# A change to a kernel

A Trainium2 kernel in raw Bass. Each change is traced through the code before it is run; then its result is given, and at the end why.

## The inputs

The reference program's inputs, by name, type and shape:

~~~text
x: int32 [8, 512]
L0_tok_W: float32 [8000, 192]
L0_attn_time_decay: float32 [192]
L0_attn_time_first: float32 [192]
L0_attn_time_mix_k: float32 [1, 1, 192]
L0_attn_time_mix_v: float32 [1, 1, 192]
L0_attn_time_mix_r: float32 [1, 1, 192]
L0_attn_Wk: float32 [192, 192]
L0_attn_Wv: float32 [192, 192]
L0_attn_Wr: float32 [192, 192]
L0_attn_Wo: float32 [192, 192]
L0_ffn_w_router: float32 [4, 192]
L0_ffn_gamma1: float32 [192]
L0_ffn_beta1: float32 [192]
L0_ffn_w1: float32 [1344, 192]
L0_ffn_b1: float32 [1344]
L0_ffn_w2: float32 [384, 960]
L0_ffn_b2: float32 [384]
L1_attn_ln1_w: float32 [192]
L1_attn_ln1_b: float32 [192]
L1_attn_ln2_w: float32 [192]
L1_attn_ln2_b: float32 [192]
L1_attn_in_proj_w: float32 [902, 192]
L1_attn_conv_w: float32 [512, 4]
L1_attn_conv_b: float32 [512]
L1_attn_dt_bias: float32 [6]
L1_attn_A_log: float32 [6]
L1_attn_D_skip: float32 [6]
L1_attn_ssm_norm_w: float32 [384]
L1_attn_out_proj_w: float32 [192, 384]
L1_attn_fc1_w: float32 [768, 192]
L1_attn_fc2_w: float32 [192, 384]
L1_ffn_Wr: float32 [192, 8]
L1_ffn_w1: float32 [8, 192, 768]
L1_ffn_w3: float32 [8, 192, 768]
L1_ffn_w2: float32 [8, 768, 192]
L1_ffn_s1: float32 [192, 768]
L1_ffn_s3: float32 [192, 768]
L1_ffn_s2: float32 [768, 192]
~~~

## The kernel

This version passes the check below. Parts that the changes do not touch are left out, as marked.

~~~python
from contextlib import ExitStack, contextmanager
import concourse.bass as bass
from concourse import mybir
ALU = mybir.AluOpType
ACT = mybir.ActivationFunctionType
F32 = mybir.dt.float32
BF16 = mybir.dt.bfloat16
I32 = mybir.dt.int32
AX_X = mybir.AxisListType.X
P = 128
C = 192
CH = C // 2
B, T = 8, 512
N = B * T
NB = N // P
# ... lines 16 to 23 left out
class Kit:
# ... lines 25 to 42 left out
    def pool_dma_sem(self, name):
        return self.whole.enter_context(self.nc.semaphore(name))
# ... lines 45 to 56 left out
def setup_constants(kit):
    nc = kit.nc
    sb = tile_maker(nc, kit.ctx)
    kit.h = sb("h", [P, NB, C])
    kit.ident = sb("ident", [P, P])
    kit.ident16 = sb("ident16", [P, P], BF16)
    kit.minus_half = sb("minus_half", [P, 8])
    kit.passed = kit.pool_dma_sem("passed")
# ... lines 65 to 124 left out
def embed_and_route(kit, a, x1, bands, dealt, moe, work, spare):
    nc = kit.nc
    R = B * EXPERTS0
    with kit.phase() as ctx:
        sb, ps = tile_maker(nc, ctx), psum_maker(nc, ctx)
        tokens = sb("tokens", [P, NB], I32)
        tok_f = sb("tok_f", [P, NB])
        in_vocab = sb("in_vocab", [P, NB])
        tok_tmp = sb("tok_tmp", [P, NB])
        row_of = sb("row_of", [P, NB], I32)
# ... lines 135 to 158 left out
        probs = sb("probs", [P, NB, EXPERTS0])
        peak = sb("peak", [P, NB])
        mass = sb("mass", [P, NB])
# ... lines 162 to 175 left out
        zeros = x1[:, :, :].rearrange("p b c -> p (b c)")[:, NB * C - CAP * CX // P:]
# ... lines 177 to 180 left out
        ones, same, before = (away[:, 0, i * P:(i + 1) * P] for i in range(3))
# ... lines 182 to 196 left out
        rows_in = [kit.pool_dma_sem(f"a_rows_in{n}") for n in range(PAIRSEQ)]
# ... lines 198 to 1294 left out
def state_space_block(kit, a, ssm):
    nc = kit.nc
    with kit.phase() as ctx:
# ... lines 1298 to 1307 left out
        past = sb("past", [P, P])
# ... lines 1309 to 1386 left out
        def _(pool):
# ... lines 1388 to 1390 left out
            def make():
# ... lines 1392 to 1396 left out
                pool.affine_select(out=past[:, :], in_=ones[:, :], compare_op=ALU.is_ge, fill=0.0, base=-1,
# ... lines 1398 to 1634 left out
        def _(pe):
# ... lines 1636 to 1683 left out
            def running_sums(t):
# ... lines 1685 to 1691 left out
                pe.matmul(bank(key)[:, R:2 * R], past[:, :], flat, start=True, stop=True)
# ... lines 1693 to 1984 left out
def past(eng, sem, n):
    if n > 0:
        eng.wait_ge(sem, n)
def experts_tower(kit, a, dealt, out, out_rows):
    nc = kit.nc
    with kit.phase() as ctx:
        sb, ps = tile_maker(nc, ctx), psum_maker(nc, ctx)
        V = [P, NB, E8]
        x1 = sb("e_x1", [P, NB, CX])
        xT = sb("e_xT", [P, B, 2, T])
        wr = sb("wr", [P, 2, E8])
        s13 = sb("e_s13", [P, 3, INNER])
        s2 = sb("e_s2", [P, IT, C])
        stats = sb("e_stats", [P, 2, J, 6])
        mv = sb("e_mv", [P, 2, J, 2])
        var_eps = sb("e_var_eps", [P, 2, J])
        rstd = sb("e_rstd", [P, 2, J])
        gate = sb("e_gate", [P, 2, T])
        f = sb("e_f", [P, FR, T])
        tag = sb("r_tag", [P, NB], I32)
        weight = sb("weight", [P, 2, NB])
        slot = sb("slot", [P, 2, NB], I32)
        logits, probs, probs2 = sb("logits", V), sb("r_probs", V), sb("r_probs2", V)
        mark8, rank8, score = sb("r_mark8", V), sb("r_rank8", V), sb("r_score", V)
        hot = [sb("r_hot0", V), sb("r_hot1", V)]
        order = sb("order", [P, E8])
        peak = sb("r_peak", [P, 2, NB])
        mass = sb("r_mass", [P, NB])
        slot_f = sb("slot_f", [P, 2, NB])
        rows = sb("r_rows", [P, 2, P])
        mark = sb("r_mark", [P, 2, P])
        mark3 = sb("r_mark3", [P, 3, 2 * P])
        tie = sb("r_tie", [P, 2, P])
        rank = sb("r_rank", [P, 2, P])
        ones = sb("r_ones", [P, P])
        same = sb("same", [P, P])
        before = sb("before", [P, P])
        hotT = sb("hotT", [E8, P])
        first_i = sb("first_i", [E8, 1], I32)
        first_f = sb("first_f", [E8, 1])
        first_slot = sb("first_slot", [P, 1])
        bits = sb("r_bits", [P, 1], I32)
        cand = sb("r_cand", [P, 3], I32)
        next3 = sb("r_next3", [P, 3], I32)
        three = sb("r_three", [P, QUARTS, 3], I32)
        add = sb("r_add", [P, 1], I32)
        above = sb("r_above", [P, 1])
        reach = sb("r_reach", [P, 3])
        count3 = sb("r_count3", [P, 3])
        count = sb("r_count", [P, 1])
        room = sb("r_room", [P, 1])
        offset = sb("r_offset", [P, 2])
        w13e = sb("m_w13", [P, 2, 3, INNER])
        w2e = sb("m_w2", [P, 2, IT, C])
        xe = sb("m_x", [P, 2, CB, CX])
        xeT = sb("m_xT", [P, 2, 2, CT])
        w_of = sb("m_w_of", [P, 2, CB])
        row_of = sb("m_row_of", [P, 2, CB], I32)
        o = sb("m_o", [P, 2, CB, C])
        ps_ts = ps("e_ps_ts", [P, 2, T])
        ps_g = ps("e_ps_g", [P, 2, T])
        ps_u = ps("e_ps_u", [P, 2, T])
        ps_o = ps("e_ps_o", [P, 2, T])
        ps_t = ps_ts[:, 0, :].rearrange("p (c n) -> p c n", c=2)
        ps_l = ps_ts[:, 1, 0:B * J * E8]
        ps_r = ps_ts[:, 1, 0:2 * P].rearrange("p (a b) -> p a b", a=2)
        ps_k = ps_ts[:, 1, 2 * P:2 * P + 8]
        ps_c = ps_o[:, 1, 0:P + 1]
        fe = f[:, :, :].rearrange("p m n -> p (m n)")[:, 0:2 * IT * CT].rearrange("p (k m n) -> p k m n", k=2, m=IT)
        gate_e = gate[:, :, :].rearrange("p b (k n) -> p b k n", k=2)
        ps_te = ps_ts[:, :, :].rearrange("p b (c n) -> p b c n", c=2)
        ps_ge = ps_g[:, :, :].rearrange("p b (k n) -> p b k n", k=2)
        ps_ue = ps_u[:, :, :].rearrange("p b (k n) -> p b k n", k=2)
        ps_oe = ps_o[:, :, :].rearrange("p b (r n) -> p b r n", r=CB)
        wr_in, s_in, var_ready, rstd_ready, xn_ready, dup_ready, xT_psum, xT_ready, logit_psum = kit.sems(
            "e_wr_in e_s_in e_var_ready e_rstd_ready e_xn_ready e_dup_ready e_xT_psum e_xT_ready e_logit_psum")
        g_psum, g_ready, u_psum, f_ready, o_psum, h_done, out_set = kit.sems(
            "e_g_psum e_g_ready e_u_psum e_f_ready e_o_psum e_h_done e_out_set")
        made, made_f, same_psum, same_ready, before_ready, shifted, exp_ready = kit.sems(
            "r_made r_made_f r_same_psum r_same_ready r_before_ready r_shifted r_exp_ready")
        score_ready, rows_psum, counted, total_ready, more_counted, more_total, slots_ready, slots_psum = kit.sems(
            "r_score_ready r_rows_psum r_counted r_total_ready r_more_counted r_more_total r_slots_ready r_slots_psum")
        slot_ready, w1_ready = kit.sems("r_slot_ready r_w1_ready")
        scattered = kit.pool_dma_sem("s_scattered")
        w_in = [kit.sem(f"m_w_in{u}") for u in range(2)]
        x_in = [kit.sem(f"m_x_in{k}") for k in range(2)]
        stored = kit.pool_dma_sem("m_stored")
        meta_ready, xeT_psum, xeT_ready, ge_psum, ge_ready, ue_psum, fe_ready, oe_psum, oe_ready, oe_free = kit.sems(
            "m_meta_ready m_xT_psum m_xT_ready m_g_psum m_g_ready m_u_psum m_f_ready m_o_psum m_o_ready m_o_free")
        block = ctx.enter_context(nc.Block())
        @block.sync
        def _(sp):
            def load_expert(e):
                for dst, src in ((w13e, a["w13e"]), (w2e, a["w2e"])):
                    sp.dma_start(dst[:, e % 2], src[e]).then_inc(w_in[e % 2], 16)
            sp.dma_start(wr[:, :, :], a["wr"]).then_inc(wr_in, 16)
            for dst, src in ((s13[:, :, :], a["s13"]), (s2[:, :, :], a["s2"])):
                sp.dma_start(dst, src).then_inc(s_in, 16)
            for e in range(2):
                load_expert(e)
            sp.wait_ge(scattered, 2 * NB * 16)
            sp.dma_start(xe[:, 0], dealt[0:CT, :].rearrange("(b p) c -> p b c", p=P)).then_inc(x_in[0], 16)
            for s in range(B):
                blocks = slice(s * J, (s + 1) * J)
                sp.wait_ge(h_done, s + 1)
                sp.dma_start(out[:, blocks, :], kit.h[:, blocks, :]).then_inc(out_set, 16)
            for n in range(1, TILES):
                e, k = n // CHUNKS, n % CHUNKS
                past(sp, xeT_psum, n - 1)
                past(sp, meta_ready, n - 1)
                sp.dma_start(xe[:, n % 2], dealt[n * CT:(n + 1) * CT, :].rearrange("(b p) c -> p b c", p=P))\
                  .then_inc(x_in[n % 2], 16)
                if k == 1 and 1 <= e < E8 - 1:
                    sp.wait_ge(oe_psum, e * CHUNKS)
                    load_expert(e + 1)
        @block.gpsimd
        def _(pool):
            def root(s):
                pool.wait_ge(var_ready, s + 1)
                past(pool, xn_ready, s - 1)
                ln_rstd(kit, pool, rstd[:, s % 2, :], var_eps[:, s % 2, :]).then_inc(rstd_ready, 1)
            root(0)
            pool.memset(hotT[:, :], 0.0).then_inc(made, 1)
            for e in range(E8):
                pool.memset(order[:, e:e + 1], float(E8 - e))
            root(1)
            pool.wait_ge(made, 1)
            pool.affine_select(out=hotT[:, :].rearrange("e (b f) -> e b f", f=E8),
                               in_=hotT[:, :].rearrange("e (b f) -> e b f", f=E8), compare_op=ALU.not_equal,
                               fill=1.0, base=0, pattern=[[0, LO], [-1, E8]], channel_multiplier=1)
            pool.memset(ones[:, :], 1.0)
            pool.iota(first_i[:, :], pattern=[[0, 1]], base=-1, channel_multiplier=CAP).then_inc(made, 1)
            root(2)
            for q in range(QUARTS):
                for n in range(3):
                    last = pool.memset(three[:, q, n:n + 1], (n + 1) << (TOP_BIT - 1 - 2 * q))
                if q == 7:
                    root(3)
            last.then_inc(made, 1)
            root(4)
            pool.iota(tag[:, :], pattern=[[-P, NB]], base=N, channel_multiplier=-1).then_inc(made, 1)
            root(5)
            pool.wait_ge(made, 4)
            pool.tensor_copy(x1[:, :, CW + 1], tag[:, :]).then_inc(made, 1)
            root(6)
            pool.wait_ge(same_ready, 1)
            pool.affine_select(out=before[:, :], in_=same[:, :], compare_op=ALU.is_gt, fill=0.0, base=0,
                               pattern=[[1, P]], channel_multiplier=-1).then_inc(before_ready, 1)
            root(7)
            pool.wait_ge(made, 5)
            pool.wait_ge(dup_ready, B)
            pool.wait_ge(slot_ready, 1)
            kit.apart(pool)
            for k in range(2):
                if k == 1:
                    pool.tensor_copy(x1[:, :, CW], weight[:, 1, :]).then_inc(w1_ready, 1)
# ... lines 2141 to 2153 stand in the diff
                pool.tensor_copy(w_of[:, n % 2, :], xe[:, n % 2, :, CW])
                pool.tensor_scalar(row_of[:, n % 2, :], xe[:, n % 2, :, CW + 1], -1.0, float(N), ALU.mult, ALU.add)\
                    .then_inc(meta_ready, 1)
            meta(0)
            for n in range(TILES):
                if n + 1 < TILES:
                    meta(n + 1)
                if n == 0:
                    pool.wait_ge(out_set, B * 16)
                pool.wait_ge(meta_ready, n + 1)
                pool.wait_ge(oe_ready, n + 1)
                kit.apart(pool)
                for r in range(CB):
                    pool.indirect_dma_start(
                        out=out_rows, out_offset=bass.IndirectOffsetOnAxis(ap=row_of[:, n % 2, r:r + 1], axis=0),
                        in_=o[:, n % 2, r, :], in_offset=None, bounds_check=N - 1, oob_is_err=False,
                        compute_op=ALU.add).then_inc(stored, 16)
                pool.wait_ge(stored, (n + 1) * CB * 16)
                pool.sem_inc(oe_free, 1)
        @block.vector
        def _(dve):
            def norm_stats(s):
                dve.drain()
                ln_stats(dve, kit.h[:, s * J:(s + 1) * J, :], stats[:, s % 2], mv[:, s % 2], var_eps[:, s % 2], 1e-5)\
                    .then_inc(var_ready, 1)
            def norm_apply(s):
                dve.wait_ge(rstd_ready, s + 1)
                ln_apply(dve, x1[:, s * J:(s + 1) * J, 0:C], kit.h[:, s * J:(s + 1) * J, :], mv[:, s % 2],
                         rstd[:, s % 2]).then_inc(xn_ready, 1)
            def hidden(q):
                s, m = q // IT, q % IT
                dve.wait_ge(g_ready, q + 1)
                dve.wait_ge(u_psum, q + 1)
                if m >= 2:
                    past(dve, o_psum, s)
                dve.tensor_tensor(f[:, q % FR, :], ps_u[:, q % 2, :], gate[:, q % 2, :], ALU.mult).then_inc(f_ready, 1)
            def residual(s):
                dve.wait_ge(o_psum, s + 1)
                blocks = slice(s * J, (s + 1) * J)
                dve.tensor_tensor(kit.h[:, blocks, :], kit.h[:, blocks, :], rows_of(ps_o)[:, :, 0:C], ALU.add)\
                   .then_inc(h_done, 1)
            norm_stats(0)
            norm_stats(1)
            norm_apply(0)
            for s in range(1, B):
                if s + 1 < B:
                    norm_stats(s + 1)
                norm_apply(s)
                hidden(s - 1)
                if s == 2:
                    dve.wait_ge(made, 2)
                    dve.tensor_copy(first_f[:, :], first_i[:, :]).then_inc(made_f, 1)
                if s == 4:
                    dve.wait_ge(same_psum, 1)
                    dve.tensor_copy(same[:, :], ps_c[:, 0:P])
                    dve.tensor_copy(first_slot[:, :], ps_c[:, P:P + 1]).then_inc(same_ready, 1)
            dve.wait_ge(logit_psum, B)
            dve.tensor_copy(logits[:, :, :], ps_l.rearrange("p (b e) -> p b e", e=E8))
            dve.drain()
            dve.tensor_reduce(peak[:, 0, :], logits[:, :, :], AX_X, ALU.max)
            dve.drain()
            dve.tensor_tensor(probs[:, :, :], logits[:, :, :], bc(peak[:, 0, :], E8), ALU.subtract).then_inc(shifted, 1)
            hidden(7)
            dve.wait_ge(exp_ready, 1)
            dve.tensor_reduce(mass[:, :], probs[:, :, :], AX_X, ALU.add)
            dve.drain()
            dve.reciprocal(mass[:, :], mass[:, :])
            dve.drain()
            dve.tensor_tensor(probs[:, :, :], probs[:, :, :], bc(mass[:, :], E8), ALU.mult)
            dve.drain()
            def best(k, p):
                dve.tensor_reduce(peak[:, k, :], p[:, :, :], AX_X, ALU.max)
                dve.drain()
                dve.tensor_tensor(mark8[:, :, :], p[:, :, :], bc(peak[:, k, :], E8), ALU.is_equal)
                dve.drain()
                dve.tensor_tensor(mark8[:, :, :], mark8[:, :, :], order[:, :].unsqueeze(1).broadcast_to(V), ALU.mult)
                dve.drain()
                dve.tensor_reduce(mass[:, :], mark8[:, :, :], AX_X, ALU.max)
                dve.drain()
                dve.tensor_tensor(hot[k][:, :, :], mark8[:, :, :], bc(mass[:, :], E8), ALU.is_equal)
# ... lines 2234 to 2248 left out
            dve.tensor_tensor(weight[:, :, :], peak[:, :, :], mass[:, :].unsqueeze(1).broadcast_to([P, 2, NB]), ALU.mult)
# ... lines 2250 to 2339 left out
            def times_gate(n, i):
                q = n * IP + i
                if i == 0:
                    past(dve, oe_psum, n - 1)
# ... lines 2344 to 2347 left out
            def weighted(n):
                dve.wait_ge(oe_psum, n + 1)
                dve.wait_ge(meta_ready, n + 1)
                past(dve, oe_free, n - 1)
# ... lines 2352 to 2365 left out
        def _(pe):
            def turned(s, half):
                pe.wait_ge(dup_ready, s + 1)
                past(pe, xT_ready, 2 * s + half)
# ... lines 2370 to 2381 left out
            def main(q):
                s, here = q // IT, slice(q % IT * P, (q % IT + 1) * P)
                past(pe, g_ready, q - 1)
                pe.matmul(ps_g[:, q % 2, :], s13[:, 0, here], xT[:, s, 0, :], start=True, stop=False)
                past(pe, f_ready, q - 1)
# ... lines 2387 to 2393 left out
            def pair(q):
                main(q)
                rest(q)
            def pair_from_rest(q):
                s, here = q // IT, slice(q % IT * P, (q % IT + 1) * P)
                past(pe, g_ready, q - 1)
                past(pe, f_ready, q - 1)
# ... lines 2401 to 2414 left out
            def outputs_free(s):
                pe.wait_ge(f_ready, (s + 1) * IT)
                past(pe, h_done, s)
# ... lines 2418 to 2451 left out
            for q in range(8, 11):
                pair(q)
# ... lines 2454 to 2458 left out
            for q in range(11, 14):
                pair(q)
# ... lines 2461 to 2466 left out
            for q in range(14, 20):
                pair(q)
# ... lines 2469 to 2474 left out
            pair(20)
            pe.wait_ge(before_ready, 1)
            offsets(1)
            pair(21)
            offsets(2)
            pair(22)
# ... lines 2481 to 2484 left out
            pair(23)
            for q in range(24, B * IT):
                if q % 2 == 0:
                    pair(q)
# ... lines 2489 to 2494 left out
            def turned_rows(n):
                pe.wait_ge(x_in[n % 2], (n // 2 + 1) * 16)
                past(pe, xeT_ready, n - 1)
# ... lines 2498 to 2501 left out
            def inner(n, i):
# ... lines 2503 to 2509 left out
                past(pe, ge_ready, q - 1)
# ... lines 2511 to 2525 left out
                if q % 2 == 0:
                    whole_rows(ps_ge, 0, True)
                    past(pe, fe_ready, q - 1)
                    whole_rows(ps_ue, 1, True)
                    row_halves(False)
                else:
                    past(pe, fe_ready, q - 1)
# ... lines 2533 to 2535 left out
            def outputs(n):
                u, b = n // CHUNKS % 2, n % 2
                pe.wait_ge(fe_ready, (n + 1) * IP)
                past(pe, oe_ready, n - 1)
# ... lines 2540 to 2564 left out
        def _(act):
# ... lines 2566 to 2572 left out
            def gated(q):
                act.wait_ge(g_psum, q + 1)
                past(act, f_ready, q - 1)
# ... lines 2576 to 2592 left out
            def gated_pair(n, i):
# ... lines 2594 to 2597 left out
                past(act, fe_ready, q - 1)
# ... lines 2599 to 2617 left out
def lm_tower(nc, a, out_rows):
# ... lines 2619 to 2621 left out
    with ExitStack() as ctx:
        kit = Kit(nc, ctx)
        setup_constants(kit)
        if PHASES > 1:
            ssm = SsmInputs(tile_maker(nc, ctx))
            with ExitStack() as layer:
                sb = tile_maker(nc, layer)
                x1 = sb("x1", [P, NB, C])
                bands = sb("bands", [P, 2, NB, EXPERTS0])
# ... lines 2631 to 2639 left out
def lay_out(i):
# ... lines 2641 to 2644 left out
    def pair(w):
# ... lines 2646 to 2661 left out
    return {
        "x": np.ascontiguousarray(np.asarray(i["x"]).reshape(NB, P).T),
        "emb": np.concatenate([i["L0_tok_W"], np.zeros((1, C), np.float32)]),
        "decay": pair(i["L0_attn_time_decay"]),
        "first": pair(i["L0_attn_time_first"]),
        "mix": np.stack([pair(np.asarray(i[f"L0_attn_time_mix_{n}"]).reshape(-1))[:, [0, 2, 1]] for n in "kvr"], axis=2),
        "wkvr": np.stack([pair(np.asarray(i[f"L0_attn_W{n}"]).T)[:, [0, 2, 1]] for n in "kvr"], axis=2),
        "wo": pair(np.asarray(i["L0_attn_Wo"]).T),
# ... lines 2670 to 2707 left out
~~~

## The check

Each version is built for the chip and then run in the instruction-level simulator with its race detector on. The run must end, and the outputs must be finite and agree with the reference within bounds. A version can fail by a data race, a semaphore race, a deadlock, NaN or inf, wrong values, a read of memory that it has not written, or a refusal by the build. The simulator fills memory that was never written with NaN and refuses most reads of bytes that still belong to an earlier tile. The race detector takes semaphore waits and drains, with what follows from them, as order. Queue order serves between TensorE's matmuls and transposes, except in the row-tile case below; on another engine it does not order a compute instruction's write after an earlier compute instruction's read, whatever the distance. It also counts as data races, when nothing orders them, two engines on one PSUM bank and 32-partition quadrant, reads included; two matmuls from different row tiles of one tiling mode into one bank and quadrant; and two Pool instructions in which different Q7 cores both read or both write the same 16 partitions, the cores being counted from each operand's start partition. A wait on an engine's compute instruction covers its earlier compute instructions. Most reads of SBUF or PSUM bytes last written under another tensor's name are refused, padding included.

## Change 1, to the kernel above

~~~diff
--- before.py
+++ after.py
@@ -2141,13 +2141,12 @@
                     pool.wait_ge(w1_ready, 1)
                     kit.apart(pool)
                 for b in range(NB):
+                    past(pool, scattered, (k * NB + b - 2) * 16)
                     pool.indirect_dma_start(
                         out=dealt, out_offset=bass.IndirectOffsetOnAxis(ap=slot[:, k, b:b + 1], axis=0),
                         in_=x1[:, b, :], in_offset=None, bounds_check=SLOTS - 1, oob_is_err=False
                     ).then_inc(scattered, 16)
-                    if (b + 1) % (NB // 2) == 0:
-                        pool.wait_ge(scattered, (k * NB + b + 1) * 16)
-            pool.wait_ge(scattered, 2 * NB * 16)
+                pool.wait_ge(scattered, (k + 1) * NB * 16)
             def meta(n):
                 pool.wait_ge(x_in[n % 2], (n // 2 + 1) * 16)
                 past(pool, oe_ready, n - 1)
~~~

### Trace

1. There is one hunk, in the scatter loop of the Pool program. It adds `past(pool, scattered, (k * NB + b - 2) * 16)` before each indirect DMA. It removes the wait under `if (b + 1) % (NB // 2) == 0`. It moves the closing wait into the `k` loop as `pool.wait_ge(scattered, (k + 1) * NB * 16)`. The objects involved are semaphore `scattered`, DRAM `dealt`, and SBUF `x1` and `slot`. No tile, bank or shape changes.

2. Names and constants: `past(eng, sem, n)` is the module-level helper that waits only when `n > 0`. The tensor called `past` is local to `state_space_block`, and no printed line of `experts_tower` rebinds the name. `N = 8 * 512 = 4096` and `NB = 32`, so there are 64 scatters. Each adds 16, for a total of 1024.

3. Can any wait hang? For k=0, b=0, 1, 2 the arguments are -32, -16 and 0, so no wait is emitted. At b=3 it is 16 with three DMAs issued (48). At b=31 it is 29*16=464 with 31 issued (496). The closing wait is 512 with 32 issued. For k=1, b=31 it is 61*16=976 with 63 issued, and the closing wait is 1024. Each target lies at or below what was issued before it, so there is no deadlock here.

4. Does the rewrite of `x1[:, :, CW]` still follow the first 32 reads? The copy `pool.tensor_copy(x1[:, :, CW], weight[:, 1, :])` runs at k=1, after `pool.wait_ge(scattered, 512)`. All 32 DMAs are issued by then and they sum to exactly 512, so that wait means every one has landed. The second batch follows `pool.wait_ge(w1_ready, 1)`.

5. Does the reader of `dealt` still follow all writes? The SP program has `sp.wait_ge(scattered, 2 * NB * 16)`, which is 1024 and the full total. Scatters remain unordered among themselves, but the old loop already had sixteen in flight, and each goes to slots from its own `slot` column. How those slots are computed is left out, and the change does not touch it. Fewer in flight brings no new overlap and no extra descriptor load.

6. What does the wait before b=3 prove? Scatters 0, 1 and 2 are issued with `.then_inc(scattered, 16)` and nothing between them. The wait is for 16. The Trainium skill's page on DMA says that on SWDGE all 16 engines post +1 independently, that engines are not ordered against each other, and that two DMAs in flight sharing one semaphore can reach a count before the earlier one has landed. So 16 may come from scatter 0 alone, from ten of scatter 0 plus six of scatter 1, or from scatter 2.

7. Does an earlier wait narrow this down? Middle trip k=0, b=16: scatters 0 to 15 are issued (256) and the wait is 14*16=224. Any fourteen DMAs' worth of increments out of sixteen can meet it. The preceding wait, 208 at b=15, was equally ambiguous, so nothing pins down which DMAs finished. At k=1, b=0, 1 and 2 the targets are 480, 496 and 512 with the count already at 512, which is unambiguous. At b=3 the target is 33*16=528 with 35 issued (560): three open DMAs, one needed, ambiguous again.

8. Did the removed form have the same trait? Its targets were 256, 512, 768 and 1024, with exactly 16, 32, 48 and 64 DMAs issued on the queue before each. Every increment was needed, so no choice existed. The `stored` wait `(n + 1) * CB * 16` likewise follows all issued DMAs, while `x_in` is split over two semaphores. The new throttle is the one printed Pool DMA wait below the issued total.

9. Does the ambiguity damage data? No access relies on the partial waits, since `x1`, `slot` and `dealt` are guarded by the full waits of 512 and 1024. Values should stay right, and no data race follows. The defect is in the semaphore: a wait that different increments can meet, which the check names as a failure in itself.

10. Weighing: full waits close the data paths, and the targets are reachable. The partial wait of 16 with 48 outstanding is present on every build, first at k=0, b=3. It would be cleared only if the detector took Pool DMAs as completing in issue order, which the skill's page on DMA does not grant. The forecast is a semaphore race on `scattered`, met at that first throttled scatter.

Verdict before the run: it fails with a semaphore race (chance of passing: 10 in 100).

### Result

The version failed with a semaphore race.

~~~text
SemaphoreRace: Pool (I-13499) waits for semaphore $136 s_scattered >= 16, which can be met by Pool (I-13490) (incremented it to 16) and also by Pool (I-13496) (incremented it to 48): on hardware the wait may pass after either.
~~~

## Trying a fix

Step 6 found it: s_scattered >= 16 is the wait before b=3. Pool I-13490, reaching 16, is likely scatter 0 and I-13496, reaching 48, scatter 2. Each of the three open scatters needs its own semaphore, which keeps the rolling window; no other printed wait has the slip.

~~~diff
--- before.py
+++ after.py
@@ -2066,5 +2066,5 @@
             "r_score_ready r_rows_psum r_counted r_total_ready r_more_counted r_more_total r_slots_ready r_slots_psum")
         slot_ready, w1_ready = kit.sems("r_slot_ready r_w1_ready")
-        scattered = kit.pool_dma_sem("s_scattered")
+        scattered = [kit.pool_dma_sem(f"s_scattered{j}") for j in range(3)]
         w_in = [kit.sem(f"m_w_in{u}") for u in range(2)]
         x_in = [kit.sem(f"m_x_in{k}") for k in range(2)]
@@ -2083,5 +2083,6 @@
             for e in range(2):
                 load_expert(e)
-            sp.wait_ge(scattered, 2 * NB * 16)
+            for j in range(3):
+                sp.wait_ge(scattered[j], (2 * NB + 2 - j) // 3 * 16)
             sp.dma_start(xe[:, 0], dealt[0:CT, :].rearrange("(b p) c -> p b c", p=P)).then_inc(x_in[0], 16)
             for s in range(B):
@@ -2142,10 +2143,12 @@
                     kit.apart(pool)
                 for b in range(NB):
-                    past(pool, scattered, (k * NB + b - 2) * 16)
+                    i = k * NB + b
+                    past(pool, scattered[i % 3], i // 3 * 16)
                     pool.indirect_dma_start(
                         out=dealt, out_offset=bass.IndirectOffsetOnAxis(ap=slot[:, k, b:b + 1], axis=0),
                         in_=x1[:, b, :], in_offset=None, bounds_check=SLOTS - 1, oob_is_err=False
-                    ).then_inc(scattered, 16)
-                pool.wait_ge(scattered, (k + 1) * NB * 16)
+                    ).then_inc(scattered[i % 3], 16)
+                for j in range(3):
+                    pool.wait_ge(scattered[j], ((k + 1) * NB + 2 - j) // 3 * 16)
             def meta(n):
                 pool.wait_ge(x_in[n % 2], (n // 2 + 1) * 16)
~~~

Scatter i waits for every earlier increment of its own semaphore, so no other increment can meet the wait. The closing counts are 11, 11, 10 scatters, then 22, 21, 21, and the SP load waits for the latter. Risks are two more semaphores held for the whole kernel and a left-out line that still uses scattered as one semaphore. Both look small beside the exact counts, so a pass is likely. Chance of passing: 89 in 100.

The patched version passed the check.

The pass confirms that per-semaphore waits remove the ambiguity and that neither the two extra semaphores nor a left-out line broke the build, which the forecast had to guess. The patch cures the fault and keeps the change's window of three open scatters. It gives up the single running total for three counts. The printed lines show no other place to mend; the patched version was not run on a chip.

## Why change 1 failed

The rule comes from the message: a wait must not be one that different increments can meet. Before the change, each wait on `scattered` asked for everything issued on it so far, so every increment was needed.

On a chip the partial wait may pass after any mix of completions. No printed access relies on it: the rewrite of `x1[:, :, CW]` and the SP load of `dealt` follow full waits. So it looks like only the checker objects (not run).

The trace in hindsight. The forecast was right, and for the real cause. Steps 6 and 8 decided it, and both hold. One clause is false: step 5 says that fewer in flight brings no new overlap. The old loop waited for everything issued before scatters 16 and 48, so scatter 15 had landed before 16 was issued, and 47 before 48. With the throttle these pairs can be in flight together, in the patched version too, and its run met no race there. The forecast does not rest on that clause. The result settles the doubt in step 10: the detector does not take these Pool DMAs as completing in issue order. That scatters in flight together, these pairs included, hit distinct slots rests on left-out lines, as step 5 said of how the slots are computed.

To carry over. When a change throttles DMAs in flight on one shared semaphore, compare each wait's value with the total issued before it: a lower value does not say which DMA has finished, unless the increments it leaves out are ordered after those it counts, or an earlier wait already covered the count, as at k=1, b=0. A wait for everything issued on that semaphore does say it.
